# A change to a kernel

A Trainium2 kernel in raw Bass. Each change is traced through the code before it is run; then its result is given, and at the end why.

## The inputs

From the reference program:

~~~python
kernel_name = 'mk_lm_tower_d1_tok_ids768_r4_644d17'
~~~

The reference program's inputs, by name, type and shape:

~~~text
x: int32 [32, 256]
L0_tok_embedding: float32 [8000, 192]
L0_tok_pos_enc: float32 [256, 192]
L0_tok_ln_g: float32 [4, 192]
L0_tok_ln_b: float32 [4, 192]
L0_tok_Win: float32 [4, 384, 192]
L0_tok_b_in: float32 [4, 384]
L0_tok_convw: float32 [4, 192, 4]
L0_tok_convb: float32 [4, 192]
L0_tok_Wd: float32 [4, 192, 192]
L0_tok_bd: float32 [4, 192]
L0_tok_WB: float32 [4, 192, 192]
L0_tok_bB: float32 [4, 192]
L0_tok_WC: float32 [4, 192, 192]
L0_tok_bC: float32 [4, 192]
L0_tok_Wout: float32 [4, 192, 192]
L0_tok_bout: float32 [4, 192]
L0_attn_wq: float32 [192, 192]
L0_attn_bq: float32 [192]
L0_attn_wk: float32 [192, 192]
L0_attn_bk: float32 [192]
L0_attn_wv: float32 [192, 192]
L0_attn_bv: float32 [192]
L0_attn_wo: float32 [192, 192]
L0_attn_bo: float32 [192]
L0_ffn_weight_t: int8 [192, 192]
L0_ffn_bias: float32 [192]
~~~

## The kernel

This version passes the check below. Parts that the changes do not touch are left out, as marked.

~~~python
from contextlib import ExitStack
import numpy as np
import concourse.bass as bass
from concourse import mybir
F32 = mybir.dt.float32
I32 = mybir.dt.int32
U32 = mybir.dt.uint32
BF16 = mybir.dt.bfloat16
ALU = mybir.AluOpType
ACT = mybir.ActivationFunctionType
AX = mybir.AxisListType.X
P = 128
D = 192
HI, LO = 128, 64
S = 256
CT = 4
# ... lines 17 to 23 left out
H, DH = 12, 16
# ... lines 25 to 32 left out
def wait(eng, sem, value):
    if isinstance(value, int) and value <= 0:
        return
    eng.wait_ge(sem, value)
def build(nc, tokens, embedding, pos_enc, w_hi_d, w_lo_d, vec_d, bout, w_qkv_d, b_qkv_d, w_out_d, b_out_d,
# ... lines 38 to 41 left out
    NCH = NT // CT
    ITEMS = L * NCH
    with ExitStack() as ctx:
# ... lines 45 to 54 left out
        ones = sb("ones", [P, 1])
# ... lines 56 to 69 left out
        idx = sb("idx", [P, NT + CT], I32)
        idx4 = sb("idx4", [P, 2, CT], I32)
        emb = sb("emb", [P, 2, CT * D])
# ... lines 73 to 81 left out
        xn = sa("xn", [P, CT, D])
        stats = sa("stats", [P, CT, 6])
        mv = sa("mv", [P, CT, 2])
        nwt = sa("nwt", [P, 8, CT])
        nwi = sa("nwi", [P, 2, CT], I32)
# ... lines 87 to 106 left out
        hc_h = sa("hc_h", [P, 2 * S])
        hc_l = sa("hc_l", [LO, 2 * S])
        ysb = sa("ysb", [P, 2, CT])
# ... lines 110 to 112 left out
        q_t = sb("q_t", [P, 2, H // 2, S], F32R)
        k_t = sb("k_t", [P, 2, H // 2, S], F32R)
# ... lines 115 to 136 left out
        B_O = (B_UH, B_ZH)
# ... lines 138 to 154 left out
        u_saved = sem("u_saved")
# ... lines 156 to 175 left out
        hc_ready = sem("hc_ready")
        o_done = sem("o_done")
        y_copied = sem("y_copied")
        x_biased = sem("x_biased")
        x_updated = sem("x_updated")
# ... lines 181 to 184 left out
        names = """norm_step xn1_ready t1_done h1_ready qk_done qk_saved roped hi_ready parts_ready v_done v_saved
            v_placed tr_done tr_saved s_done max_done mt_done mt_saved st_done exp_done av_done
            ot_saved or_done o_step o_ready ott_done ott_saved wo_done x1_biased x1_ready xn2_ready
            q_step xq_ready xt_done xt_saved ff_done x2_biased y_ready""".split()
        (norm_step, xn1_ready, t1_done, h1_ready, qk_done, qk_saved, roped, hi_ready, parts_ready, v_done, v_saved,
         v_placed, tr_done, tr_saved, s_done, max_done, mt_done, mt_saved, st_done, exp_done, av_done,
         ot_saved, or_done, o_step, o_ready, ott_done, ott_saved, wo_done, x1_biased, x1_ready, xn2_ready,
         q_step, xq_ready, xt_done, xt_saved, ff_done, x2_biased, y_ready) = [sem(name) for name in names]
# ... lines 193 to 195 left out
        def tile_of(c, k):
            return bass.ds((c * CT + k) * D, D)
# ... lines 198 to 208 left out
                            l * NCH + base - lag + 2 * j, l, base - lag + 2 * j, (base - lag) % 2))
                for m in range(l * NCH + last, (l + 1) * NCH):
                    step(lambda lag, m=m: item(m - lag))
            for m in range(ITEMS, ITEMS + 4):
                step(lambda lag, m=m: item(m - lag))
        def item(n):
            return (n, n // NCH, n % NCH, n % 2) if 0 <= n < ITEMS else None
        def first_of_layer(it):
            return isinstance(it[0], int) and it[2] == 0
        SPLIT_CHUNK = (NT * D - 2 * L * W_SPLIT) // (CT * D)
        assert SPLIT_CHUNK > L
        SEQ = NT // 2
        LEAD2 = 10
        def steps2(eng, step):
            for m in range(LEAD2):
                step(lambda lag, m=m: m if lag is None else seq(m - lag))
            with eng.Fori(0, (SEQ - LEAD2) // 2) as j:
                for s in range(2):
                    step(lambda lag, s=s, j=j: LEAD2 + s + 2 * j if lag is None else (
                        LEAD2 + s - lag + 2 * j, (LEAD2 + s - lag) % 2))
            for m in range(SEQ, SEQ + 7):
                step(lambda lag, m=m: m if lag is None else seq(m - lag))
        def seq(n):
            return (n, n % 2) if 0 <= n < SEQ else None
        def rows_of(n, k):
            return bass.ds((2 * n + k) * D, D)
# ... lines 235 to 241 stand in the diff
        def _(sp):
            sp.dma_start(tok_i[:], tokens).then_inc(s_tok, 16)
            sp.dma_start(pos[:], pos_enc.rearrange("(h p) d -> p h d", p=P)).then_inc(s_pos, 16)
            sp.dma_start(vec[:], vec_d).then_inc(s_w, 16)
            for l in range(L):
                sp.dma_start(arrived(l, 0), w_hi_d[:, l, 0:W_SPLIT]).then_inc(s_layer[l], 16)
                sp.dma_start(arrived(l, 1), w_lo_d[:, l, 0:W_SPLIT]).then_inc(s_layer[l], 16)
                sp.dma_start(wo_hi[:, l, :], w_hi_d[:, l, W_O:W_O + D]).then_inc(s_layer[l], 16)
                sp.dma_start(wo_lo[:, l, :], w_lo_d[0:LO, l, W_O:W_O + D]).then_inc(s_layer[l], 16)
                sp.dma_start(bo_row[:, l, :], bout[l:l + 1, :].broadcast_to([P, D])).then_inc(s_layer[l], 16)
            for k, (lo, hi) in enumerate(((0, P), (P, D))):
                sp.dma_start(w_qkv[0:hi - lo, k, :], w_qkv_d[lo:hi]).then_inc(s_w2, 16)
                sp.dma_start(w_out[0:hi - lo, k, :], w_out_d[lo:hi]).then_inc(s_w2, 16)
                sp.dma_start(w_ffn_words[0:hi - lo, k, :], w_ffn_d[lo:hi]).then_inc(s_w2, 16)
            sp.dma_start(b_qkv[:], b_qkv_d.broadcast_to([P, 3 * D])).then_inc(s_w2, 16)
            sp.dma_start(b_out[:], b_out_d.broadcast_to([P, D])).then_inc(s_w2, 16)
            sp.dma_start(b_ffn[:], b_ffn_d.broadcast_to([P, D])).then_inc(s_w2, 16)
            sp.dma_start(rope[:], rope_d).then_inc(s_w2, 16)
            def step(at):
                it = at(3)
                if it is not None:
                    n, s = it
                    wait(sp, mt_saved, n + 1)
                    for j in range(2):
                        sp.dma_start(q_t[HS * j + AUG:HS * j + AUG + 1, s, :, :].bitcast(F32),
                                     mx_t[j * H // 2:(j + 1) * H // 2, s, :].bitcast(F32)).then_inc(mt_placed[s], 16)
                it = at(7)
                if it is not None:
                    n, s = it
                    wait(sp, y_ready, n + 1)
# ... lines 272 to 278 left out
        def _(pool):
# ... lines 280 to 283 left out
            nc.gpsimd.memset(ones[:], 1.0).then_inc(s_ones, 1)
            def index(n, c, s):
                wait(pool, x_loaded, n - 1)
                wait(pool, s_idx4, n)
                nc.gpsimd.tensor_copy(idx4[:, s, :], idx[:, bass.ds(c * CT, CT)]).then_inc(s_idx4, 1)
            def gather(n, c, s):
                for k in range(CT):
# ... lines 291 to 300 left out
            def bias_rows(it):
# ... lines 302 to 304 left out
                rows = x[:, bass.ds(c * CT * D, CT * D)].rearrange("p (k d) -> p k d", d=D)
                nc.gpsimd.tensor_tensor(rows, rows, bo_row[:, l, :][:, None, :].broadcast_to([P, CT, D]),
# ... lines 307 to 313 left out
            def product(it):
# ... lines 315 to 320 left out
                nc.gpsimd.tensor_tensor(hc_h[:], hs_h[:, s].rearrange("p b t -> p (b t)"),
# ... lines 322 to 325 left out
                nc.gpsimd.tensor_tensor(hc_h[0:LO, :], hc_h[0:LO, :], hc_l[:], ALU.add).then_inc(hc_ready, 1)
# ... lines 327 to 345 left out
            pool.wait_ge(x_updated, ITEMS)
# ... lines 347 to 356 left out
            def step2(at):
                it = at(3)
                if it is not None:
                    n, s = it
                    wait(pool, v_saved, n + 1)
# ... lines 362 to 367 left out
                if it is not None:
                    n, s = it
                    for t in range(2):
                        wait(pool, qk_saved, 2 * n + t + 1)
# ... lines 372 to 401 left out
        def _(pe):
# ... lines 403 to 413 left out
            def uv(it):
# ... lines 415 to 421 left out
                wait(pe, x_updated, n - 2)
# ... lines 423 to 427 left out
            def z_c(it):
                if it is None:
                    return
                n, l, c, s = it
                x = (ucr_h[:, s, :], ucr_r[:, s, :], ucr_l[:, s, :])
                wait(pe, uc_ready, n + 1)
                wait(pe, x_updated, n - 1)
                wait(pe, decay_ready, n)
                product_of(l, H_Z, *x, B_ZH)
                product_of(l, L_Z, *x, B_ZCL).then_inc(z_done, 1)
            def transposes(it):
                if it is None:
                    return
                n, l, c, s = it
                wait(pe, xn_ready, n + 1)
                wait(pe, inp_step, 2 * (n - 2))
                for k in range(CT):
                    nc.tensor.transpose(B_TH[:, k * P:(k + 1) * P], xn[:, k, 0:HI], ident[:])
                for k in range(CT):
                    last = nc.tensor.transpose(B_TL[0:LO, k * P:(k + 1) * P], xn[:, k, HI:D], ident[:])
                last.then_inc(t_done, 1)
            def ahead(n, k):
                return min(n + k, ITEMS) if isinstance(n, int) else n + k
            def rows(it):
                if it is None:
                    return
# ... lines 454 to 460 stand in the diff
                    if k == 2:
                        wait(pe, decay_ready, ahead(n, 2))
                    tk = slice(k * P, (k + 1) * P)
# ... lines 464 to 471 stand in the diff
                    return
                n, l, c, s = it
                x = (ucr_h[:, s, :], ucr_r[:, s, :], ucr_l[:, s, :])
                wait(pe, inp_step, 2 * n)
                wait(pe, ht_full, ahead(n, 3))
                product_of(l, H_B, *x, B_BH)
                product_of(l, L_B, *x, B_BL).then_inc(b_done, 1)
                wait(pe, cb_ready, n)
                product_of(l, H_C, *x, B_CH).then_inc(c_done, 1)
            def step(at):
                uv(at(2))
                z_c(at(3))
                transposes(at(1))
                rows(at(4))
                b_c(at(3))
            steps(pe, step)
            pe.wait_ge(s_w2, W2_ALL)
            pe.wait_ge(s_const, 6)
            def rows_turned(src, dst, idn):
                for k in range(2):
                    nc.tensor.transpose(dst[:, k * P:(k + 1) * P], src[:, k, 0:HI], idn)
                for k in range(2):
                    last = nc.tensor.transpose(dst[0:LO, S + k * P:S + (k + 1) * P], src[:, k, HI:D], idn)
                return last
            def rows_times(turned, k, w, cols, dst):
                nc.tensor.matmul(dst, turned[:, k * P:(k + 1) * P], w[:, 0, cols], start=True, stop=False)
                return nc.tensor.matmul(dst, turned[0:LO, S + k * P:S + (k + 1) * P], w[0:LO, 1, cols],
                                        start=False, stop=True)
            def turn_heads(it, g):
                if it is None:
                    return
                n, s = it
# ... lines 504 to 510 stand in the diff
            def scores(it, g):
                if it is None:
                    return
                n, s = it
                wait(pe, tr_saved, 6 * n + g + 1)
                wait(pe, max_done, 6 * n + g)
                for t in range(2):
                    for j in range(2):
                        q = slice(HS * j, HS * j + HS)
                        last = nc.tensor.matmul(B_S[j][:, t * S:(t + 1) * S], q_t[q, s, g, t * P:(t + 1) * P],
                                                k_t[q, s, g, :], start=True, stop=True)
                last.then_inc(s_done, 1)
            def scores_t(it, g):
                if it is None:
                    return
                n, s = it
                wait(pe, mt_placed[s], 16 * (n - s) + 32)
                wait(pe, exp_done, 6 * n + g)
                for t in range(2):
                    for j in range(2):
                        q = slice(HS * j, HS * j + HS)
                        last = nc.tensor.matmul(B_ST[j][:, t * S:(t + 1) * S], k_t[q, s, g, t * P:(t + 1) * P],
                                                q_t[q, s, g, :], start=True, stop=True)
                last.then_inc(st_done, 1)
            def values(it, p):
# ... lines 536 to 540 left out
                if p == 0:
                    wait(pe, ot_saved, n)
# ... lines 543 to 564 left out
            def project_qk(it, t):
# ... lines 566 to 568 left out
                wait(pe, h1_ready, n + 1)
# ... lines 570 to 577 left out
            def turn_back(it, t):
# ... lines 579 to 581 left out
                wait(pe, ot_saved, n + 1)
# ... lines 583 to 592 left out
            def project_o(it):
                if it is None:
                    return
                n, s = it
                wait(pe, ott_saved, n + 1)
                for t in range(2):
                    last = rows_times(or_t, t, w_out, slice(0, D), B_WO[:, t * D:(t + 1) * D])
                last.then_inc(wo_done, 1)
            def turn_xq(it):
                if it is None:
                    return
                n, s = it
                wait(pe, xq_ready, n + 1)
                rows_turned(xq, B_XT.bitcast(BF16), identb[:]).then_inc(xt_done, 1)
            def feed_forward(it):
                if it is None:
                    return
                n, s = it
                wait(pe, xt_saved, n + 1)
                for t in range(2):
                    last = rows_times(xq_t, t, w_ffn, slice(0, D), B_FF[:, t * D:(t + 1) * D])
                last.then_inc(ff_done, 1)
            def emptied(at, lag, sem_, count, add):
                it = at(lag)
                if it is not None:
                    wait(pe, sem_, count * it[0] + add)
            def step2(at):
# ... lines 620 to 627 stand in the diff
                        emptied(at, 2, tr_saved, 6, 2)
                        turn_back(at(5), 0)
# ... lines 630 to 651 stand in the diff
                        project_qk(at(1), 0)
                    elif g == 2:
                        emptied(at, 5, o_ready, 2, 1)
                        project_qk(at(1), 1)
# ... lines 656 to 663 stand in the diff
        def _(act):
            act.wait_ge(s_w, 16)
            act.wait_ge(s_pad, 2)
            act.wait_ge(s_nbd, 1)
            def round_weights(l):
                act.wait_ge(s_layer[l], W_LAYER)
                for k, w in enumerate((w_hi, w_lo)):
                    act.activation(w[:, l, :], arrived(l, k), ACT.Identity).then_inc(w_rounded, 1)
            def v(l, part, which):
                return vec[:, l, part, which:which + 1]
            def save_u(it):
                if it is None:
                    return
                n, l, c, s = it
                wait(act, u_done, n + 1)
                wait(act, taps, 6 * n)
                act.activation(u_h[:, :, 3:3 + S], B_UH[:].rearrange("p (b t) -> p b t", b=2), ACT.Identity,
                               bias=v(l, 0, V_BU)).then_inc(u_saved, 1)
                act.activation(u_l[:, :, 3:3 + S], B_UVL[0:LO, :].rearrange("p (b t) -> p b t", b=2), ACT.Identity,
                               bias=v(l, 1, V_BU)[0:LO]).then_inc(u_saved, 1)
            def first_tap(it):
                if it is None:
                    return
                n, l, c, s = it
                wait(act, uc_ready, n - 1)
                wait(act, scan_step, n - 1)
                wait(act, u_saved, 2 * n + 1)
                act.activation(uc_h[:, s], u_h[:, :, 3:3 + S], ACT.Identity, scale=v(l, 0, V_W3),
                               bias=v(l, 0, V_CB)).then_inc(tap_first, 1)
                wait(act, u_saved, 2 * n + 2)
                act.activation(uc_l[:, s], u_l[:, :, 3:3 + S], ACT.Identity, scale=v(l, 1, V_W3)[0:LO],
                               bias=v(l, 1, V_CB)[0:LO]).then_inc(tap_first, 1)
            def decay(it):
# ... lines 697 to 701 left out
                wait(act, hc_ready, n - 1)
# ... lines 703 to 706 left out
                act.activation(cb_l[:, s], B_ZCL[LO:P, :].rearrange("p (b t) -> p b t", b=2), ACT.Identity,
                               bias=v(l, 1, V_BC)[LO:P]).then_inc(decay_ready, 1)
            def affine(it):
# ... lines 710 to 714 left out
                act.activation(ht_h[:], B_TH[:], ACT.Identity, scale=v(l, 0, V_G), bias=v(l, 0, V_B))
                act.activation(ht_l[:], B_TL[0:LO, :], ACT.Identity, scale=v(l, 1, V_G)[0:LO],
# ... lines 717 to 719 left out
                act.activation(htr_h[:], ht_h[:], ACT.Identity)
                act.activation(htr_l[LO:P, :], ht_l[:], ACT.Identity)
                act.activation(htr_l[0:LO, :], ht_l[:], ACT.Identity).then_inc(ht_rounded, 1)
            def round_uc(it):
# ... lines 724 to 728 left out
                act.activation(ucr_h[:, s, :], uc_h[:, s].rearrange("p b t -> p (b t)"), ACT.Identity)
                for half in (slice(LO, P), slice(0, LO)):
                    last = act.activation(ucr_l[half, s, :], uc_l[:, s].rearrange("p b t -> p (b t)"), ACT.Identity)
# ... lines 732 to 741 left out
            def save_c(it):
# ... lines 743 to 746 left out
                wait(act, hc_ready, n)
                act.activation(cb_h[:], B_CH[:].rearrange("p (b t) -> p b t", b=2), ACT.Identity,
# ... lines 749 to 757 left out
                gates(at(2))
                save_c(at(3))
            steps(act, step)
            act.wait_ge(s_const, 6)
            act.wait_ge(s_w2, W2_ALL)
            act.activation(w_ffn[:, 0, :], w_ffn_words[:, 0, :].bitcast(I8), ACT.Identity)
            act.activation(w_ffn[0:LO, 1, :], w_ffn_words[0:LO, 1, :].bitcast(I8), ACT.Identity)
            act.activation(identr[:], ident[:], ACT.Identity)
            act.activation(identb[:], ident[:], ACT.Identity).then_inc(s_const, 1)
            def turned(src, dst, t_sem, n, done):
                wait(act, t_sem, n + 1)
                act.activation(dst[:, 0:S], src[:, 0:S], ACT.Identity)
                act.activation(dst[0:LO, S:2 * S], src[0:LO, S:2 * S], ACT.Identity).then_inc(done, 1)
            def exps(it, g):
                if it is None:
                    return
                n, s = it
                wait(act, st_done, 6 * n + g + 1)
                wait(act, av_done, 3 * n + g // 2 - 1)
                for j in range(2):
                    last = act.activation(probs[:, (s + g // 2) % 2, g % 2, 2 * j * S:2 * (j + 1) * S], B_ST[j][:], ACT.Exp,
                                          scale=float(DH) ** -0.5)
                last.then_inc(exp_done, 1)
            def save_heads(it, g):
                if it is None:
                    return
# ... lines 784 to 791 stand in the diff
                n, s = it
                wait(act, roped, 4 * n + 2 * t + 2)
                wait(act, tr_done, 6 * (n - 1))
                for o, at_ in ((0, (0, 2 * DH)), (1, (0, DH))):
                    for a_ in at_:
                        last = act.activation(parts[:, s, t, o, :, a_:a_ + DH],
                                              qk_rows[:, s, t, o * D:(o + 1) * D].rearrange("p (h d) -> p h d", d=DH),
                                              ACT.Identity)
                last.then_inc(hi_ready, 1)
            def save_max(it):
                if it is None:
                    return
                n, s = it
                wait(act, mt_done, n + 1)
                wait(act, mt_placed[s], 16 * (n - s))
                act.activation(mx_t[:, s, :], B_MT[0:H, 0:S], ACT.Identity, scale=-1.0).then_inc(mt_saved, 1)
            def save_o(it):
                if it is None:
                    return
                n, s = it
                wait(act, av_done, 3 * (n + 1))
                act.activation(o_t[:, 0:2 * S], B_OT[:], ACT.Identity)
# ... lines 814 to 822 stand in the diff
                    if g == 0:
# ... lines 824 to 833 stand in the diff
            steps2(act, step2)
        @block.vector
        def _(dve):
            nc.vector.memset(u_h[:, :, 0:3], 0.0).then_inc(s_pad, 1)
            nc.vector.memset(u_l[:, :, 0:3], 0.0).then_inc(s_pad, 1)
            dve.wait_ge(s_tok, 16)
            nc.vector.tensor_copy(tok_f[:], tok_i[:]).then_inc(s_tokstep, 1)
            dve.wait_ge(s_tokstep, 1)
            nc.vector.tensor_scalar(tok_n[:], tok_f[:], 0.0, float(V), ALU.is_lt, ALU.mult).then_inc(s_tokstep, 1)
            dve.wait_ge(s_tokstep, 2)
            nc.vector.tensor_tensor(tok_f[:], tok_f[:], tok_n[:], ALU.add).then_inc(s_tokstep, 1)
            dve.wait_ge(s_tokstep, 3)
            nc.vector.tensor_scalar(tok_n[:], tok_f[:], 0.0, float(V - 1), ALU.max, ALU.min).then_inc(s_tokstep, 1)
            nc.vector.memset(idx[:, NT:NT + CT], 0).then_inc(s_idx, 1)
            dve.wait_ge(s_tokT, 1)
            nc.vector.tensor_copy(idx[:, 0:NT], B_ZH[:, 0:NT]).then_inc(s_idx, 1)
            dve.wait_ge(s_w, 16)
            nc.vector.tensor_scalar(vec[:, :, :, V_BD], vec[:, :, :, V_BD], -1.0, None, ALU.mult).then_inc(s_nbd, 1)
            def split_weights(l):
                for k, (w, w_rest) in enumerate(((w_hi, w_hi_rest), (w_lo, w_lo_rest))):
                    dve.wait_ge(w_rounded, 2 * l + k + 1)
                    nc.vector.tensor_tensor(w_rest[:, l, :], arrived(l, k), w[:, l, :].bitcast(F32),
                                            ALU.subtract).then_inc(w_split, 1)
            def v(l, part, which):
                return vec[:, l, part, which:which + 1]
            LN = 14
            def place(n, c, s):
# ... lines 861 to 865 left out
                wait(dve, s_emb[s], 8 * CT * (n - s) + 16 * CT)
                nc.vector.tensor_tensor(
                    x[:, bass.ds(c * CT * D, CT * D)].rearrange("p (b h d) -> p b (h d)", b=2, h=2),
# ... lines 869 to 871 left out
            def statistics(it):
# ... lines 873 to 875 left out
                if l > 0:
                    wait(dve, x_updated, n - NCH + 1)
                    wait(dve, ln_step, LN * n)
                    wait(dve, xn_ready, n)
                elif isinstance(n, int) and n == NCH - 1:
                    dve.wait_ge(x_loaded, NCH)
                for k in range(CT):
                    last = nc.vector.bn_stats(stats[:, k, :], x[:, tile_of(c, k)])
                last.then_inc(ln_step, 1)
            def layernorm(it, waited):
                if it is None:
                    return
                n, l, c, s = it
                if not waited:
                    wait(dve, ln_step, LN * n + 1)
                for k in range(CT):
                    last = nc.vector.bn_aggr(mv[:, k, :], stats[:, k, :])
                last.then_inc(ln_step, 1)
                wait(dve, ln_step, LN * n + 2)
                ve, y2, a, y = nwt[:, 0, :], nwt[:, 1, :], nwt[:, 2, :], nwt[:, 3, :]
                nc.vector.tensor_scalar(ve, mv[:, :, 1], EPS, None, ALU.add).then_inc(ln_step, 1)
                wait(dve, ln_step, LN * n + 3)
                nc.vector.tensor_scalar(nwi[:, 0, :], ve.bitcast(I32), 1, None, ALU.logical_shift_right).then_inc(ln_step, 1)
                wait(dve, ln_step, LN * n + 4)
                nc.vector.tensor_scalar(y.bitcast(I32), nwi[:, 0, :], -1.0, RSQRT_MAGIC, ALU.mult, ALU.add).then_inc(ln_step, 1)
                for r in range(3):
                    wait(dve, ln_step, LN * n + 5 + 3 * r)
                    nc.vector.tensor_tensor(y2, y, y, ALU.mult).then_inc(ln_step, 1)
                    wait(dve, ln_step, LN * n + 6 + 3 * r)
                    nc.vector.scalar_tensor_tensor(out=a, in0=y2, scalar=-0.5, in1=ve, op0=ALU.mult,
                                                   op1=ALU.mult).then_inc(ln_step, 1)
# ... lines 907 to 912 stand in the diff
                    last = nc.vector.tensor_scalar(xn[:, k, :], x[:, tile_of(c, k)], mv[:, k, 0:1], y[:, k:k + 1],
                                                   ALU.subtract, ALU.mult)
                last.then_inc(xn_ready, 1)
            def other_taps(it, statistics_of):
                if it is None:
                    return
                n, l, c, s = it
                if statistics_of is not None:
                    wait(dve, ln_step, LN * statistics_of[0] + 1)
                for k in range(3):
                    for part in range(2):
                        if k == 0:
                            wait(dve, tap_first, 2 * n + 1 + part)
                        else:
                            wait(dve, taps, 6 * n + 2 * (k - 1) + part + 1)
                        uk = u_l[:, :, k:k + S] if part else u_h[:, :, k:k + S]
                        uc = uc_l[:, s] if part else uc_h[:, s]
                        w = v(l, part, V_W0 + k)
                        nc.vector.scalar_tensor_tensor(out=uc, in0=uk, scalar=w[0:LO] if part else w, in1=uc,
                                                       op0=ALU.mult, op1=ALU.add).then_inc(taps, 1)
            def recurrence(it):
                if it is None:
                    return
                n, l, c, s = it
                wait(dve, b_done, n + 1)
# ... lines 938 to 945 left out
                wait(dve, hc_ready, n - 1)
# ... lines 947 to 952 left out
                                                        initial=0.0, op0=ALU.mult, op1=ALU.add)
                last.then_inc(scan_step, 1)
            def residual(it):
                if it is None:
                    return
                n, l, c, s = it
                wait(dve, o_done, n + 1)
                wait(dve, x_biased, n + 1)
                for b in range(2):
                    nc.vector.tensor_copy(ysb[:, s, 2 * b:2 * b + 2], B_O[b][:, 2 * D:2 * D + 2]).then_inc(y_copied, 1)
                wait(dve, y_copied, 2 * n + 2)
                for k in (2, 3, 0, 1):
                    xt = x[:, tile_of(c, k)]
                    last = nc.vector.scalar_tensor_tensor(out=xt, in0=B_O[k // 2][:, (k % 2) * D:(k % 2 + 1) * D],
                                                          scalar=ysb[:, s, k:k + 1], in1=xt, op0=ALU.mult, op1=ALU.add)
                last.then_inc(x_updated, 1)
            dve.wait_ge(s_pos, 16)
            place(0, 0, 0)
            def step(at):
                it = at(-1)
                if it is not None and it[1] == 0:
                    place(it[0], it[2], it[3])
                statistics(at(0))
                other_taps(at(2), at(0))
                layernorm(at(0), at(2) is not None)
# ... lines 978 to 983 stand in the diff
            dve.wait_ge(s_w2, W2_ALL)
            dve.wait_ge(x_updated, ITEMS)
            nc.vector.memset(st2[:], 0.0).then_inc(norm_step, 1)
            dve.wait_ge(norm_step, 1)
            NORM = 15
            def norm_statistics(m, first, second):
                for it, k0 in ((first, 0), (second, 2)):
                    if it is not None:
                        for k in range(2):
                            last = nc.vector.bn_stats(st2[:, k0 + k, :], x[:, rows_of(it[0], k)])
                last.then_inc(norm_step, 1)
            def norm_stage(m, k):
                if not isinstance(m, int) or m < SEQ + 6:
                    wait(dve, norm_step, NORM * m + 2 + k)
                    ve, y2, a, y, mean = nwt2[:, 0, :], nwt2[:, 1, :], nwt2[:, 2, :], nwt2[:, 3, :], mv2[:]
                    if k == 0:
                        wait(dve, xn1_ready, min(m, SEQ) if isinstance(m, int) else m)
                        wait(dve, xn2_ready, m - 6)
                        nc.vector.tensor_tensor(mean, st2[:, :, 1], st2[:, :, 4], ALU.add)
                        nc.vector.tensor_tensor(a, st2[:, :, 1], st2[:, :, 4], ALU.subtract)
                        last = nc.vector.tensor_tensor(y2, st2[:, :, 2], st2[:, :, 5], ALU.add)
                    elif k == 1:
                        nc.vector.tensor_scalar(mean, mean, 0.5, None, ALU.mult)
                        nc.vector.tensor_scalar(y2, y2, 1.0 / D, EPS, ALU.mult, ALU.add)
                        last = nc.vector.scalar_tensor_tensor(out=a, in0=a, scalar=0.25, in1=a, op0=ALU.mult,
                                                              op1=ALU.mult)
                    elif k == 2:
                        last = nc.vector.tensor_tensor(ve, a, y2, ALU.add)
                    elif k == 3:
                        last = nc.vector.tensor_scalar(nwi2[:], ve.bitcast(I32), 1, None, ALU.logical_shift_right)
                    elif k == 4:
                        last = nc.vector.tensor_scalar(y.bitcast(I32), nwi2[:], -1.0, RSQRT_MAGIC, ALU.mult, ALU.add)
                    elif (k - 5) % 3 == 0:
                        last = nc.vector.tensor_tensor(y2, y, y, ALU.mult)
                    elif (k - 5) % 3 == 1:
                        last = nc.vector.scalar_tensor_tensor(out=a, in0=y2, scalar=-0.5, in1=ve, op0=ALU.mult,
                                                              op1=ALU.mult)
                    else:
                        last = nc.vector.scalar_tensor_tensor(out=y, in0=a, scalar=1.5, in1=y, op0=ALU.add,
                                                              op1=ALU.mult)
                    last.then_inc(norm_step, 1)
# ... lines 1025 to 1033 left out
            def maxima(it, g):
                if it is None:
                    return
                n, s = it
                wait(dve, s_done, 6 * n + g + 1)
                wait(dve, mt_done, n - 1)
                for j in range(2):
                    last = nc.vector.tensor_reduce(mx[:, s, :, j * H // 2 + g], B_S[j][:].rearrange("p (t k) -> p t k", t=2),
                                                   AX, ALU.max)
                last.then_inc(max_done, 1)
            def save_qk(it, t):
# ... lines 1045 to 1049 left out
                nc.vector.tensor_tensor(qk_rows[:, s, t, :], B_QK[t][:, 0:2 * D], b_qkv[:, 0:2 * D], ALU.add
                                        ).then_inc(qk_saved, 1)
            def save_v(it):
                if it is None:
                    return
                n, s = it
                wait(dve, v_done, n + 1)
                wait(dve, v_placed, n - 1)
                nc.vector.tensor_copy(v_rows[:, s].rearrange("p t d -> p (t d)"), B_V[:, 0:2 * D]).then_inc(v_saved, 1)
# ... lines 1059 to 1070 left out
            def add_attention(it):
# ... lines 1072 to 1077 left out
                nc.vector.tensor_tensor(r, B_WO[:, 0:2 * D], r, ALU.add).then_inc(x1_ready, 1)
            def quantise(it, k):
                if it is None:
                    return
                n, s = it
                if k == 0:
                    wait(dve, xn2_ready, n + 1)
                    nc.vector.tensor_scalar(xn2[:], xn2[:], 50.0, ROUND, ALU.mult, ALU.add).then_inc(q_step, 1)
                elif k == 1:
                    wait(dve, q_step, 2 * n + 1)
                    nc.vector.tensor_scalar(xn2[:], xn2[:], ROUND - 128.0, ROUND + 127.0, ALU.max, ALU.min
                                            ).then_inc(q_step, 1)
                else:
                    wait(dve, q_step, 2 * n + 2)
                    wait(dve, xt_done, n)
                    nc.vector.tensor_scalar(xq[:], xn2[:], ROUND, None, ALU.subtract).then_inc(xq_ready, 1)
            def finish(it):
                if it is None:
                    return
                n, s = it
                wait(dve, ff_done, n + 1)
                wait(dve, x2_biased, n + 1)
                wait(dve, s_out[s], 8 * (n - s))
                nc.vector.scalar_tensor_tensor(out=y_out[:, s].rearrange("p k d -> p (k d)"), in0=B_FF[:, 0:2 * D],
                                               scalar=EFF, in1=x[:, bass.ds(n * 2 * D, 2 * D)], op0=ALU.mult,
                                               op1=ALU.add).then_inc(y_ready, 1)
            def step2(at):
                m, first, second = at(None), at(0), at(6)
                if second is not None:
                    wait(dve, x1_ready, second[0] + 1)
# ... lines 1108 to 1145 stand in the diff
    angle = (np.arange(S, dtype=np.float32)[:, None] / timescale[None, :]).reshape(2, P, R).transpose(1, 0, 2)
    cos, sin = np.cos(angle), np.sin(angle)
    return np.stack([np.stack([cos, cos], axis=2), np.stack([-sin, sin], axis=2)], axis=1).astype(np.float32)
def kernel(**inputs):
    import numpy as _np
    import concourse.bacc as _bacc
    from concourse import mybir as _mybir
    from concourse.bass_utils import run_bass_kernel_spmd as _run
    g = {k: _np.asarray(v) for k, v in inputs.items()}
    tokens = _np.ascontiguousarray(g["x"].reshape(-1, P))
    mats = {"u": g["L0_tok_Win"][:, :D], "v": g["L0_tok_Win"][:, D:], "z": g["L0_tok_Wd"], "B": g["L0_tok_WB"],
            "C": g["L0_tok_WC"]}
    wt = _np.concatenate([mats[k][:, :HI] for k in "uvzBC"] + [mats[k][:, HI:] for k in "BuvzC"]
                         + [g["L0_tok_Wout"]], axis=1).transpose(2, 0, 1)
    w_hi = _np.ascontiguousarray(wt[:HI])
    w_lo = _np.ascontiguousarray(_np.concatenate([wt[HI:], wt[HI:]], axis=0))
    b_in, cw = g["L0_tok_b_in"], g["L0_tok_convw"]
    vec = _np.stack([g["L0_tok_ln_g"], g["L0_tok_ln_b"], b_in[:, :D], b_in[:, D:], cw[:, :, 0], cw[:, :, 1],
                     cw[:, :, 2], cw[:, :, 3], g["L0_tok_convb"], g["L0_tok_bd"], g["L0_tok_bB"], g["L0_tok_bC"]],
                    axis=-1).transpose(1, 0, 2)
    vec = _np.stack([vec[:HI], _np.concatenate([vec[HI:], vec[HI:]], axis=0)], axis=2)
    arrays = {
        "tokens_dram": tokens, "embedding_dram": g["L0_tok_embedding"], "pos_dram": g["L0_tok_pos_enc"],
        "w_hi_dram": w_hi, "w_lo_dram": w_lo, "vec_dram": vec, "bout_dram": g["L0_tok_bout"],
        "w_qkv_dram": _np.concatenate([g["L0_attn_wq"], g["L0_attn_wk"], g["L0_attn_wv"]], axis=0).T,
        "b_qkv_dram": _np.concatenate([g["L0_attn_bq"], g["L0_attn_bk"], g["L0_attn_bv"]])[None],
# ... lines 1172 to 1182 left out
~~~

## The check

Each version is built for the chip and then run in the instruction-level simulator with its race detector on. The run must end, and the outputs must be finite and agree with the reference within bounds. A version can fail by a data race, a semaphore race, a deadlock, NaN or inf, wrong values, a read of memory that it has not written, or a refusal by the build. The simulator fills memory that was never written with NaN and refuses most reads of bytes that still belong to an earlier tile.

## Change 1, to the kernel above

~~~diff
--- before.py
+++ after.py
@@ -235,7 +235,8 @@
         B_S, B_ST, B_OT, B_OT2 = (B_UH, B_VH), (B_UVL, B_ZH), B_BH, B_BL
         B_W = (B_ZCL, B_CH)
         B_H1, B_MT, B_QK, B_OR, B_V, B_OTT, B_FF, B_WO = (
-            B_W[1], B_W[0], (B_W[0], B_W[1]), (B_W[1], B_W[0]), B_W[0], B_W[1], B_W[1], B_W[0])
+            B_W[1], B_W[0], (B_W[0], B_W[1]), (B_W[1], B_W[0]), B_W[0], B_W[1], B_W[1], B_W[1])
+        B_HEADS = [B_W[k] for k in (0, 1, 0, 1, 0, 0)]
         B_XT = B_OT2[:, S:2 * S]
         block = ctx.enter_context(nc.Block())
         @block.sync
@@ -454,7 +455,6 @@
                 n, l, c, s = it
                 if first_of_layer(it):
                     pe.wait_ge(s_layer[l], W_LAYER)
-                wait(pe, hc_ready, n + 1)
                 wait(pe, sv_ready, n + 1)
                 wait(pe, u_saved, 2 * ahead(n, 3))
                 for k in range(CT):
@@ -464,8 +464,10 @@
                     o = B_O[k // 2][:, (k % 2) * D:(k % 2 + 1) * D]
                     nc.tensor.matmul(o, sv_h[:, s, tk], wo_hi[:, l, :], start=True, stop=False)
                     nc.tensor.matmul(o, sv_l[:, s, tk], wo_lo[:, l, :], start=False, stop=True)
-                    last = nc.tensor.matmul(B_O[k // 2][:, 2 * D + k % 2:2 * D + k % 2 + 1], hc_h[:, tk],
-                                            ones[:, 0:1], start=True, stop=True)
+                wait(pe, hc_ready, n + 1)
+                for k in range(CT):
+                    last = nc.tensor.matmul(B_O[k // 2][:, 2 * D + k % 2:2 * D + k % 2 + 1],
+                                            hc_h[:, k * P:(k + 1) * P], ones[:, 0:1], start=True, stop=True)
                 last.then_inc(o_done, 1)
             def b_c(it):
                 if it is None:
@@ -504,7 +506,7 @@
                 wait(pe, parts_ready, 2 * (n + 1))
                 for o in range(2):
                     for t in range(2):
-                        last = nc.tensor.transpose(B_W[g % 2][:, (2 * o + t) * P:(2 * o + t + 1) * P].bitcast(F32R),
+                        last = nc.tensor.transpose(B_HEADS[g][:, (2 * o + t) * P:(2 * o + t + 1) * P].bitcast(F32R),
                                                    parts[:, s, t, o, 2 * g:2 * g + 2, :].rearrange("p h d -> p (h d)"),
                                                    identr[:])
                 last.then_inc(tr_done, 1)
@@ -620,8 +622,6 @@
                 for g in range(6):
                     scores_t(at(4), g)
                     if g == 1:
-                        emptied(at, 5, ot_saved, 1, 1)
-                        turn_xq(at(7))
                         emptied(at, 2, tr_saved, 6, 1)
                         turn_max(at(3))
                     elif g == 2:
@@ -630,22 +630,24 @@
                     elif g == 3:
                         emptied(at, 2, tr_saved, 6, 3)
                         turn_back(at(5), 1)
+                        emptied(at, 5, ot_saved, 1, 1)
+                        turn_xq(at(7))
                     elif g == 4:
                         emptied(at, 2, tr_saved, 6, 4)
                         turn_o(at(5))
                     elif g == 5:
-                        emptied(at, 2, tr_saved, 6, 5)
+                        emptied(at, 5, ott_saved, 1, 1)
                         project_o(at(5))
                     scores(at(3) if g == 0 else at(2), (g - 1) % 6)
-                    emptied(at, *((6, x1_ready, 1, 1), (1, h1_ready, 1, 1), (1, qk_saved, 2, 1), (1, qk_saved, 2, 2),
-                                  (1, v_saved, 1, 1), (7, y_ready, 1, 1))[g])
+                    emptied(at, *((3, tr_saved, 6, 6), (1, h1_ready, 1, 1), (1, qk_saved, 2, 1), (1, qk_saved, 2, 2),
+                                  (1, v_saved, 1, 1), (2, tr_saved, 6, 5))[g])
                     turn_heads(at(2), g)
                     if g == 0:
                         emptied(at, 8, xt_saved, 1, 1)
                     if g % 2 == 0:
                         values(at(5) if g == 0 else at(4), (g // 2 - 1) % 3)
                     if g == 0:
-                        emptied(at, 3, tr_saved, 6, 6)
+                        emptied(at, 8, y_ready, 1, 1)
                         turn_x1(at(1))
                     elif g == 1:
                         emptied(at, 3, mt_saved, 1, 1)
@@ -656,8 +658,8 @@
                     elif g == 3:
                         emptied(at, 5, o_ready, 2, 2)
                         project_v(at(1))
-                    elif g == 4:
-                        emptied(at, 5, ott_saved, 1, 1)
+                    elif g == 5:
+                        emptied(at, 5, x1_ready, 1, 1)
                         feed_forward(at(7))
             steps2(pe, step2)
         @block.scalar
@@ -784,8 +786,8 @@
                 n, s = it
                 wait(act, tr_done, 6 * n + g + 1)
                 wait(act, st_done, 6 * (n - 2) + g + 1)
-                act.activation(q_t[:, s, g, :], B_W[g % 2][:, 0:S], ACT.Identity)
-                act.activation(k_t[:, s, g, :], B_W[g % 2][:, S:2 * S], ACT.Identity).then_inc(tr_saved, 1)
+                act.activation(q_t[:, s, g, :], B_HEADS[g][:, 0:S], ACT.Identity)
+                act.activation(k_t[:, s, g, :], B_HEADS[g][:, S:2 * S], ACT.Identity).then_inc(tr_saved, 1)
             def high_parts(it, t):
                 if it is None:
                     return
@@ -814,9 +816,9 @@
                 act.activation(o_t[:, 2 * S:3 * S], B_OT2[:, 0:S], ACT.Identity).then_inc(ot_saved, 1)
             def step2(at):
                 for g in range(6):
-                    exps(at(4), g)
                     if g == 1:
                         save_max(at(3))
+                    exps(at(4), g)
                     if g == 4 and at(5) is not None:
                         turned(B_OTT, or_t, ott_done, at(5)[0], ott_saved)
                     save_heads(at(2), g)
@@ -824,10 +826,9 @@
                         save_o(at(5))
                         if at(1) is not None:
                             turned(B_H1, h1_t, t1_done, at(1)[0], h1_ready)
-                    elif g == 1:
+                    elif g == 3:
                         if at(7) is not None:
                             turned(B_XT.bitcast(BF16), xq_t, xt_done, at(7)[0], xt_saved)
-                    elif g == 3:
                         high_parts(at(1), 0)
                     elif g == 4:
                         high_parts(at(1), 1)
@@ -907,6 +908,11 @@
                     wait(dve, ln_step, LN * n + 7 + 3 * r)
                     nc.vector.scalar_tensor_tensor(out=y, in0=a, scalar=1.5, in1=y, op0=ALU.add,
                                                    op1=ALU.mult).then_inc(ln_step, 1)
+            def normed_rows(it):
+                if it is None:
+                    return
+                n, l, c, s = it
+                y = nwt[:, 3, :]
                 wait(dve, ln_step, LN * n + 14)
                 wait(dve, t_done, n)
                 for k in range(CT):
@@ -978,6 +984,7 @@
                 if isinstance(at(1), tuple) and isinstance(at(1)[0], int) and at(1)[0] < L:
                     split_weights(at(1)[0])
                 residual(at(4))
+                normed_rows(at(0))
                 recurrence(at(3))
             steps(dve, step)
             dve.wait_ge(s_const, 7)
@@ -1108,38 +1115,36 @@
                 maxima(at(3), 5)
                 if first is not None or second is not None:
                     norm_statistics(m, first, second)
-                for k in range(5):
+                for k in range(7):
                     norm_stage(m, k)
                 maxima(at(2), 0)
-                norm_stage(m, 5)
-                norm_stage(m, 6)
+                norm_stage(m, 7)
+                norm_stage(m, 8)
                 save_qk(at(1), 0)
-                norm_stage(m, 7)
+                norm_stage(m, 9)
                 normalise(at(5), 0)
-                norm_stage(m, 8)
+                norm_stage(m, 10)
                 maxima(at(2), 1)
-                norm_stage(m, 9)
+                norm_stage(m, 11)
+                norm_stage(m, 12)
                 save_qk(at(1), 1)
-                norm_stage(m, 10)
+                norm_stage(m, 13)
                 normalise(at(5), 1)
-                norm_stage(m, 11)
                 maxima(at(2), 2)
-                norm_stage(m, 12)
-                save_v(at(1))
-                norm_stage(m, 13)
-                maxima(at(2), 3)
                 if first is not None:
                     wait(dve, t1_done, first[0] - 1)
                 norm_rows(m, first, 0, xn1[:, at(0)[1]] if first is not None else None, xn1_ready)
+                save_v(at(1))
                 if second is not None:
                     wait(dve, xq_ready, second[0])
                 norm_rows(m, second, 2, xn2, xn2_ready)
+                maxima(at(2), 3)
                 quantise(second, 0)
-                finish(at(7))
                 quantise(second, 1)
                 add_attention(at(5))
+                maxima(at(2), 4)
                 quantise(second, 2)
-                maxima(at(2), 4)
+                finish(at(7))
             steps2(dve, step2)
 def rope_table():
     timescale = np.float32(10000.0) ** (np.float32(2.0) * np.arange(R, dtype=np.float32) / np.float32(DH))
~~~

### Trace

1. Hunks in order.
   - `B_WO` moves from `B_W[0]` to `B_W[1]`. New list `B_HEADS` = W0,W1,W0,W1,W0,W0 (head group 5 was W1).
   - `rows`: the `hc_ready` wait and the four hc columns follow the eight product matmuls.
   - `turn_heads` writes `B_HEADS[g]`.
   - PE `step2`: `turn_xq` moves from g=1 to g=3, `feed_forward` from g=4 to g=5, and several `emptied` waits change.
   - ACT: `save_heads` reads `B_HEADS[g]`, `save_max` precedes `exps` at g=1, and the xq evacuation moves from g=1 to g=3.
   - DVE phase one: the tail of `layernorm` becomes `normed_rows`, run after `residual(at(4))`.
   - DVE `step2`: norm stages, `save_v`, maxima and `finish` are reordered.

2. `rows`: do the early products lose a guard? They read `sv_h`, `sv_l`, `wo_*` and write `B_O` = (B_UH, B_ZH). At step m the item is n=m-4. `uv(at(2))` wrote UH for n+2, and `wait(pe, u_saved, 2 * ahead(n, 3))` covers its read. `z_c(at(3))` wrote ZH for n+1, and `decay_ready, ahead(n, 2)` stands before k=2. The residual of n-1 is covered by `x_updated, n - 1` in `z_c` (its n is m-3, so m-4 updates). `hc_ready` guards only `hc_h`, and the wait still precedes its readers.

3. Do the flags survive? Each product group closes before the next `start=True` in that bank. The hc matmuls at columns 384 and 385 start and stop alone. `first_mm` clears bits and not data, as the Trainium skill's PSUM page says, so the finished columns 0 to 383 stand. The slice `k * P:(k + 1) * P` equals the old `tk`.

4. `normed_rows`: `ln_step` increments per item are statistics 1, aggregate 1, epsilon, shift and magic 3, Newton 9, giving 14. The wait `LN * n + 14` matches, and `y` is redefined locally. Between `layernorm(at(0))` and this call only residual and split work run, and neither writes `nwt` or `mv`. The residual writes the chunk of item m-4, a different chunk. The next overwrite of `mv` comes in the next step behind that step's wait for `ln_step` `LN * n + 1`, whose `bn_stats` is issued after these reads, as before.

5. Does the new order cycle? `residual(m-4)` needs `o_done` from PE step m. That PE step first runs `transposes(m-1)`, needing `xn_ready` ≥ m, given by DVE step m-1. The product of item m-4 needs the recurrence of m-4, also from DVE step m-1. So the printed engines make no cycle. The lines of Pool's `bias_rows` and the lag of `product` are left out. A cycle would need Pool to wait for xn of item m ahead of the product of m-4. Nothing printed shows that, so a small doubt remains.

6. W0 through a middle step of PE:
   - g0: `(3, tr_saved, 6, 6)` clears old group 5, then heads 0.
   - g1: tr_saved +1, then MT; `mt_saved`, then QK0.
   - g2: `qk_saved` +1, then heads 2.
   - g3: tr_saved +3, then OR1; `o_ready` +2, then V.
   - g4: `v_saved`, then heads 4.
   - g5: tr_saved +5, then heads 5.

   Every overwrite follows the wait for the preceding reader.

7. W1:
   - g0: `(8, y_ready, 1, 1)` clears the old FF, then H1.
   - g1: `h1_ready`, then heads 1.
   - g2: tr_saved +2, then OR0; `o_ready` +1, then QK1.
   - g3: `qk_saved` +2, then heads 3.
   - g4: tr_saved +4, then OTT.
   - g5: `ott_saved`, then WO; `x1_ready`, then FF.

   The moved `B_WO` is thus bracketed on both sides.

8. Ends of the pipeline, where `at(lag)` is None. At m=2, H1 reuses W1 after QK1 of m=1, cleared at g3 of m=1. At m=3, W1 last held heads 3, cleared at g4 of m=2. At m=6, the last holder was WO of item 0; `emptied(at, 5, x1_ready, 1, 1)` ran at m=5 outside `feed_forward`'s own None test. At m=8, `y_ready` ≥ 1 matches item 0. At m=SEQ+2, MT follows heads 5 of the same at(3), cleared at g0. The last `feed_forward` is item SEQ-1 at m=SEQ+6, the last trip.

9. `B_XT` lies in the bank of B_OT2. `turn_xq` at g3 waits `ot_saved` of at(5), so save_o has read it. ACT reads XT late in its g3, and PE reaches `values(at(4), 1)` at g4 without `xt_saved`. Does p=1 write B_OT2? The `values` addresses are left out. `save_o` takes `o_t[:, 0:2 * S]` from B_OT and the third S columns from B_OT2, and there are three p, so p=2 is the one expected there. It runs at the next g0 behind `emptied(at, 8, xt_saved, 1, 1)`. This is an inference from the printed layout, and the weakest point.

10. `xq_t`: ACT rewrites it only after `xt_done` of the next item. PE issues that transpose after the earlier `feed_forward`, and the skill's TensorE page says matmuls complete in program order. `xq` itself is held by `wait(dve, xt_done, n)`.

11. ACT order. `save_max` now waits `mt_done` before `exps(at(4), 1)`. PE's `turn_max` follows `scores_t(..,1)`, which needs exp 6n+1 from g0, and tr_saved +1, also g0. Exp 6n+2 is first wanted by `scores_t(..,2)`, later, so no loop. At g3 the XT evacuation needs `turn_xq`, issued by PE before heads 3.

12. DVE order. Stages run 0-6, 7, 8, 9, 10, 11, 12, 13: fourteen, each once, plus statistics for 15 = NORM. `maxima(2,2)` precedes `save_v`: PE issues scores 2 at g3 before `project_v`. `maxima(2,3)` needs scores at g4, issued before PE's `v_saved` wait. `add_attention` needs `project_o`, issued at g5 before scores 4. Scores 4 needs max_done +4, given by `maxima(2,3)`. PE's `x1_ready` wait is met by `add_attention`, which stands before `maxima(2,4)`.

13. `finish(at(7))` waits `ff_done` last. PE's `feed_forward` at g5, with the `emptied` wait just ahead of it, needs only `xt_saved` and `x1_ready`. Next step's `turn_x1` waits `y_ready`, and nothing `finish` wants lies beyond it. `quantise(second, 2)` waits `xt_done` of at(7), from g3 of this step. `norm_rows` second waits `xq_ready` from the previous step before touching `xn2`.

14. Weighing: no fault was followed to an end. The riskiest new access is FF into W1 right after WO, closed by `emptied(at, 5, x1_ready, 1, 1)`, with the old FF closed by `emptied(at, 8, y_ready, 1, 1)`. Residual doubt sits in the unseen `values` addresses (a PSUM race) and in Pool's phase-one order (a deadlock). The forecast is a pass.

Verdict before the run: it passes the check (chance of passing: 87 in 100).

### Result

The version failed with a data race.

~~~text
PsumBankConflict: PSUM bank conflict (core 0): DVE READ(bank0) and the earlier PE WRITE(bank0) both use PSUM bank 0, partitions 0-31, and nothing orders them: the earlier instruction is PE instruction #3830 and engine DVE is only synchronized with PE instructions through #3814.
Prior Instruction I-4129 :  PE Matmult wait:S[u_saved]>=128 out=[dt.float32@bank0_set:[[512, 128], [1, 192]]] in=[dt.float32@wo_hi_set+576:[[768, 128], [1, 192]], dt.float32@sv_h_set+512:[[1024, 128], [1, 128]]] start_tensor_calc=True stop_tensor_calc=False tile_size=(128, 128) tile_position=(0, 0) 
Current Instruction I-12621 : DVE TensorCopy wait:S[x_biased]>=63 out=[dt.float32@ysb_set:[[8, 128], [1, 2]]] in=[dt.float32@bank0_set+384:[[512, 128], [1, 2]]]  update:S[y_copied]++1
~~~

## Trying a fix

The reader is the first ysb copy in residual: x_biased >= 63 is n + 1 for item 62. The writer belongs to rows: wo_hi, sv_h offset 512 is s=1, k=0, and u_saved >= 128 is 2 * ahead(n, 3) clamped, so ITEMS is 64 and the item is 63. Bank 0 is B_UH. In PE step 67, uv(at(2)) and z_c(at(3)) get None, so neither x_updated wait is issued; trace step 2 relied on the one in z_c. Before the change, hc_ready >= 64 likely implied the recurrence of item 63, which follows residual of item 62 in DVE step 66. Moving that wait behind the products exposed both B_O banks. A repair can require x_updated >= n inside rows, before k=0; putting hc_ready back would undo the reordering. The printed phase-two emptied waits show no such gap in the tail.

~~~diff
--- before.py
+++ after.py
@@ -457,4 +457,5 @@
                     pe.wait_ge(s_layer[l], W_LAYER)
                 wait(pe, sv_ready, n + 1)
+                wait(pe, x_updated, n)
                 wait(pe, u_saved, 2 * ahead(n, 3))
                 for k in range(CT):
~~~

For item 63 the wait asks for 63 residuals, so item 62 has left both B_O banks before k=0 and k=2. In middle steps z_c already asks for the same count. DVE gives it in step m-1 from the previous o_done, so no cycle arises. The tail of phase two recounts cleanly; left-out Pool lines and the values addresses, never reached behind this fault, are the remaining risk. Chance of passing: 88 in 100.

The patched version passed the check.

The patched version passed, which bears out the missing order in the last trip; it was not run on a chip. The patch cures the fault. It gives up only the overlap of item 63's products with the residual of item 62, and `z_c` asks for the same count in the other trips. The printed code shows no second place to mend. The tries' "likely" about `hc_ready` rests on left-out lines of `product`.

## Why change 1 failed

A wait inside a stage is issued only in the trips in which that stage has an item; the last count it asked for still holds afterwards, but a later trip may need a higher one. In the drain, a neighbour that returns on None takes its waits with it, and the clamped counts in `ahead` had already been required by earlier trips. Before the change, `wait(pe, hc_ready, n + 1)` protected both banks of `B_O`, likely through the recurrence that `product` consumes.

A chip would be exposed too. The `start=True` product can overwrite columns 0 to 191 of `B_UH` before the residual reads them. The Trainium skill's PSUM page says that overlapping access by two engines to one bank and quadrant raises `PSUM_COLLISION`, with wrong reads. No run on a chip is shown.

The trace in hindsight. Step 2 went wrong. It closed the question with "The residual of n-1 is covered by `x_updated, n - 1` in `z_c`" and then said "`hc_ready` guards only `hc_h`". The arithmetic holds for a middle step, but it assumed that `z_c` runs beside every `rows`.

The printed `for m in range(ITEMS, ITEMS + 4)` and `item(n)` give the trip to test, m=ITEMS+3, and `z_c` begins `if it is None: return`. Asking what else the `hc_ready` wait implied, by way of `recurrence(at(3))` issued after `residual(at(4))`, would have pointed to its likely second role.

Step 8 tested the pipeline ends only for `step2`. Step 14 therefore named the wrong riskiest access, and its statement that no fault was followed to an end came from the missed trip. Its two residual doubts are not what the message reports, and the patched version passed with those places untouched.

To carry over. When a wait moves later in a software-pipelined loop, list every buffer it protected through transitive order, and recheck the drain trips, where a neighbouring stage gets None and its waits vanish.
